# A change to a kernel

A Trainium2 kernel in Tile. Each change is traced through the code before it is run; then its result is given, and at the end why.

## The inputs

The reference program's inputs, by name, type and shape:

~~~text
L0_attn_x: float32 [8, 1024, 512]
L0_attn_W1: float32 [512, 3072]
L0_attn_b1: float32 [3072]
L0_attn_W2: float32 [1024, 512]
L0_attn_b2: float32 [512]
L0_attn_init_h: float32 [1024]
L0_ffn_gate_w: float32 [512, 32]
L0_ffn_shared_gate_w: float32 [512, 1024]
L0_ffn_shared_up_w: float32 [512, 1024]
L0_ffn_shared_down_w: float32 [1024, 512]
L0_ffn_routed_gate_w: float32 [32, 512, 1024]
L0_ffn_routed_up_w: float32 [32, 512, 1024]
L0_ffn_routed_down_w: float32 [32, 1024, 512]
~~~

## The kernel

This version passes the check below. Parts that the changes do not touch are left out, as marked.

~~~python
from contextlib import ExitStack
import concourse.bass as bass
import concourse.tile as tile
from concourse import mybir
from concourse.masks import make_identity
from concourse._compat import with_exitstack
FP = mybir.dt.float32
I32 = mybir.dt.int32
AF = mybir.ActivationFunctionType
ALU = mybir.AluOpType
AX = mybir.AxisListType
ET = mybir.EngineType
DRAM = bass.MemoryType.DRAM
PSUM = bass.MemoryType.PSUM
P = 128
T = 512
NT = T // P
C = 384
CT = C // P
WIDTHS = (
    376, 352, 336, 320, 320, 312, 304, 296, 296, 296, 288, 280, 280, 280, 272, 272,
    272, 264, 264, 264, 256, 256, 248, 248, 248, 240, 240, 240, 232, 232, 224, 224,
)
EPS = 1e-5
# ... lines 25 to 42 left out
):
    nc = tc.nc
    B, S, H = x.shape
    N = B * S
    DI = init_h.shape[0]
    E, _, I = rgate_w.shape
    KH = H // P
    NJ = DI // P
    NI = I // P
    NTILE = N // P
    NCHUNK = N // T
    CPS = S // T
    assert len(WIDTHS) == E and max(WIDTHS) <= C and list(WIDTHS) == sorted(WIDTHS, reverse=True)
    KOV = -(-(N - WIDTHS[-1]) // C)
    least = [sum(w + 1 for w in WIDTHS[E - m :]) for m in range(1, E + 1)]
    MAXOV = max(m + 1 + (N - n) // C for m, n in enumerate(least) if n <= N)
    NCOL = (E + MAXOV) * CT
    xf = x.rearrange("b s h -> (b s) h")
    of = out.rearrange("b s h -> (b s) h")
    const = ctx.enter_context(tc.tile_pool(name="const", bufs=1))
    dram = ctx.enter_context(tc.tile_pool(name="dram", bufs=1, space=DRAM))
    rec1 = dram.tile([N + 1, H], FP, name="rec1")
    rec2 = dram.tile([N + 1, 3 * H], FP, name="rec2")
    def work(name):
        return pools["work"].tile([P, 512], FP, tag="w", name=name)
    pools = {}
    ident = const.tile([P, P], FP, name="ident")
    make_identity(nc, ident)
    ones = const.tile([P, P], FP, name="ones")
    nc.vector.memset(ones, 1.0)
    upper = const.tile([P, P], FP, name="upper")
# ... lines 74 to 77 left out
    def iota(name, n, step, base, cm=0):
        ti = const.tile([P, n], I32, name=name + "_i", tag="iota_i")
        nc.gpsimd.iota(ti, pattern=[[step, n]], base=base, channel_multiplier=cm)
        tf = const.tile([P, n], FP, name=name)
        nc.vector.tensor_copy(tf, ti)
        return tf
    NIO = max(NCOL, P)
# ... lines 85 to 87 left out
    wid = const.tile([P, E], FP, name="wid")
# ... lines 89 to 91 left out
    mhalf = const.tile([P, NT], FP, name="mhalf")
    nc.vector.memset(mhalf, -0.5)
    gw = const.tile([P, KH, E], FP, name="gw")
    nc.sync.dma_start(out=gw, in_=gate_w.rearrange("(k p) e -> p k e", p=P))
    b2b = const.tile([P, H], FP, name="b2b")
    nc.sync.dma_start(out=b2b, in_=b2.unsqueeze(0).to_broadcast([P, H]))
    carry = const.tile([P, NJ], FP, name="carry")
    rank = const.tile([P, NTILE], FP, name="rank")
    emax = const.tile([P, NTILE], FP, name="emax")
    idx = const.tile([P, NCOL], I32, name="idx")
    ovexp = const.tile([P, MAXOV], I32, name="ovexp")
    nov = const.tile([P, 1], I32, name="nov")
    eid = const.tile([P, E], I32, name="eid")
    def expert(where):
        e = nc.values_load(
            where, engines=[ET.SP], min_val=0, max_val=E - 1,
            skip_runtime_bounds_check_because="the numbers of experts, or a count of them, clamped",
        )
        return [w[bass.ds(e, 1)].rearrange("o a b -> (o a) b") for w in (rgate_w, rup_w, rdown_w)]
    class Chunk:
        def __init__(self, alloc, alloc_w, name, cols, width, w_src):
            self.alloc, self.alloc_w, self.name, self.w_src = alloc, alloc_w, name, w_src
            self.width = width
            self.tiles = [
                (t, min(P, width - t * P), cols[t]) for t in range(-(-width // P))
            ]
        def weights(self):
            self.wt = []
            for tag, src, k in zip("gud", self.w_src(), (KH, KH, NI)):
                w = self.alloc_w([P, KH * I], f"{self.name}_w{tag}")
                w = w.rearrange("p (k f) -> p k f", k=k)
                nc.sync.dma_start(out=w, in_=src.rearrange("(k p) f -> p k f", p=P))
                self.wt.append(w)
        def _gather(self, rec, width, tag):
            rows = []
            for t, n, col in self.tiles:
                r = self.alloc([P, width], tag, f"{self.name}_{tag}_{t}")
                nc.gpsimd.indirect_dma_start(
                    out=r[:n, :], out_offset=None, in_=rec[:, :],
                    in_offset=bass.IndirectOffsetOnAxis(ap=col[:n, :], axis=0),
                )
                rows.append(r)
            return rows
        def gather_in(self):
            self.xs = self._gather(rec1, H, "xs")
        def gather_rest(self):
            self.rest = self._gather(rec2, 3 * H, "rest")
        def transpose(self, t):
            if t >= len(self.tiles):
                return
            n = self.tiles[t][1]
            if t == 0:
                self.xsT = self.alloc([P, KH, C], "xsT", f"{self.name}_xsT")
            ps = work(f"{self.name}_tp{t}")
            for k in range(KH):
                nc.tensor.transpose(
                    ps[:, k * P : k * P + n], self.xs[t][:n, k * P : (k + 1) * P], ident[:n, :n]
                )
            nc.vector.tensor_copy(
                self.xsT[:, :, t * P : t * P + n],
                ps.rearrange("p (k q) -> p k q", k=KH)[:, :, :n],
            )
        def compute(self, between):
            wg, wu, wd = self.wt
            xsT, alloc, name, W = self.xsT, self.alloc, self.name, self.width
            accs = [pools["acc"].tile([P, H], FP, tag="acc", name=f"{name}_acc{m}") for m in range(KH)]
            def down(j, h):
                for m in range(KH):
                    nc.tensor.matmul(
                        accs[m][:, :W], lhsT=wd[:, j, m * P : (m + 1) * P], rhs=h[:, :W],
                        start=(j == 0), stop=(j == NI - 1),
                    )
            last = None
            for j in range(NI):
                g = work(f"{name}_g{j}")
                u = work(f"{name}_u{j}")
                for o, w in ((g, wg), (u, wu)):
                    for k in range(KH):
                        nc.tensor.matmul(
                            o[:, :W], lhsT=w[:, k, j * P : (j + 1) * P], rhs=xsT[:, k, :W],
                            start=(k == 0), stop=(k == KH - 1),
# ... lines 173 to 177 left out
                nc.vector.tensor_tensor(h[:, :W], sig[:, :W], u[:, :W], ALU.mult)
                if last is not None:
                    down(*last)
                last = (j, h)
# ... lines 182 to 185 left out
            for m in range(KH):
                nc.scalar.copy(self.yT[:, m, :W], accs[m][:, :W])
        def finish(self, t):
            if t >= len(self.tiles):
                return
            _, n, col = self.tiles[t]
            name, alloc, r = self.name, self.alloc, self.rest[t]
            ps = work(f"{name}_tb{t}")
            for m in range(KH):
                nc.tensor.transpose(
                    ps[:n, m * P : (m + 1) * P], self.yT[:, m, t * P : t * P + n], ident
                )
            z = alloc([P, H], "z", f"{name}_z{t}")
            nc.vector.tensor_tensor(z[:n, :], ps[:n, :], r[:n, 2 * H :], ALU.add)
            s = alloc([P, H], "s", f"{name}_s{t}")
            nc.scalar.activation(s[:n, :], z[:n, :], AF.Sigmoid)
            nc.vector.tensor_tensor(z[:n, :], z[:n, :], s[:n, :], ALU.mult)
            nc.vector.tensor_tensor(z[:n, :], z[:n, :], r[:n, H : 2 * H], ALU.mult)
            nc.vector.tensor_tensor(z[:n, :], z[:n, :], r[:n, :H], ALU.add)
            nc.gpsimd.indirect_dma_start(
                out=of[:, :], out_offset=bass.IndirectOffsetOnAxis(ap=col[:n, :], axis=0),
                in_=z[:n, :], in_offset=None, bounds_check=N - 1, oob_is_err=False,
            )
    NW = 7
    turn = iter(range(3 * E))
    def alloc_w(shape, name):
        i = next(turn) % NW
        return pools["wa" if i < 4 else "wb"].tile(shape, FP, tag=f"w{i}", name=name)
    def alloc2(shape, tag, name):
        bufs = {"xs": 2 * CT, "xsT": 2, "sig": 2, "h": 3, "z": 3, "s": 2, "yT": 2, "rest": CT + 1}
        pool = pools["in" if tag in ("xs", "xsT") else "by"]
        return pool.tile(shape, FP, tag=tag, name=name, bufs=bufs[tag])
    chunks = [
        Chunk(
            alloc2, alloc_w, f"e{e}", [idx[:, e * CT + t : e * CT + t + 1] for t in range(CT)],
            WIDTHS[e], lambda e=e: expert(eid[0:1, e : e + 1]),
        )
        for e in range(E)
    ]
    KINDS = "fihgu"
    NP = DI // (2 * P)
    JC = NP * len(KINDS)
    SC = 7 * JC
    NJOB = NCHUNK * JC
    HT = T // 2
    KQ = KH // 2
    cols = {
        "f": (W1, DI), "i": (W1, 2 * DI), "h": (W1, 0), "g": (sgate_w, 0), "u": (sup_w, 0),
    }
    sdram = [dram.tile([P, 4 * KQ * P], FP, name=f"sdram{q}") for q in range(JC)]
    c1 = ExitStack()
    wd = c1.enter_context(tc.tile_pool(name="wd", bufs=1))
    hp = c1.enter_context(tc.tile_pool(name="hp", bufs=11))
    xp = c1.enter_context(tc.tile_pool(name="xp", bufs=6))
    op = c1.enter_context(tc.tile_pool(name="op", bufs=2))
    sm = c1.enter_context(tc.tile_pool(name="sm", bufs=2))
    one = c1.enter_context(tc.tile_pool(name="one", bufs=1))
    ps_u = c1.enter_context(tc.tile_pool(name="ps_u", bufs=1, space=PSUM))
    pools["work"] = c1.enter_context(tc.tile_pool(name="ps_p", bufs=1, space=PSUM))
    cj = ExitStack()
    jp = cj.enter_context(tc.tile_pool(name="jp", bufs=2, side="right"))
    ps_b = cj.enter_context(tc.tile_pool(name="ps_b", bufs=3, space=PSUM, side="right"))
    ps_c = cj.enter_context(tc.tile_pool(name="ps_c", bufs=2, space=PSUM, side="right"))
    ps_a = cj.enter_context(tc.tile_pool(name="ps_a", bufs=1, space=PSUM, side="right"))
    now = 0
    steps = {}
    def at(slot, what, *args):
        assert slot >= now
        steps.setdefault(slot, []).append(lambda: what(*args))
    xnTs = {}
    class Prep:
        def __init__(self, c):
            self.c = c
            self.xs = {}
        def load(self, t):
            i = self.c * NT + t
            x_t = xp.tile([P, H], FP, tag="x", name=f"x{i}")
            nc.sync.dma_start(out=x_t, in_=xf[i * P : (i + 1) * P, :])
            self.xs[t] = x_t
        def stats(self, t):
            i = self.c * NT + t
            if t == 0:
                self.mv = sm.tile([P, NT, 2], FP, tag="mv", name=f"mv{self.c}")
            st = sm.tile([P, 6], FP, tag="st", name=f"st{i}")
            nc.vector.bn_stats(st, self.xs[t])
            nc.vector.bn_aggr(self.mv[:, t, :], st)
            nc.sync.dma_start(out=rec2[i * P : (i + 1) * P, :H], in_=self.xs[t])
            if t == NT - 1:
                self.rs = sm.tile([P, NT], FP, tag="rs", name=f"rs{self.c}")
                nc.vector.tensor_scalar(self.rs, self.mv[:, :, 1], EPS, None, ALU.add)
                nc.gpsimd.tensor_tensor(self.rs, self.rs, mhalf, ALU.pow)
        def normal(self, t):
            nc.vector.tensor_scalar(
                self.xs[t], self.xs[t], self.mv[:, t, 0:1], self.rs[:, t : t + 1],
                ALU.subtract, ALU.mult,
            )
        def transpose(self, t):
            if t == 0:
                xnTs[self.c] = jp.tile([P, KH, T], FP, tag="xnT", name=f"xnT{self.c}")
            tp = work(f"tp{self.c * NT + t}")
            for k in range(KH):
                nc.tensor.transpose(
                    tp[:, k * P : (k + 1) * P], self.xs[t][:, k * P : (k + 1) * P], ident
                )
            nc.scalar.copy(
                xnTs[self.c][:, :, t * P : (t + 1) * P],
                tp.rearrange("p (k q) -> p k q", k=KH),
            )
        def router(self):
            lgp = work(f"lgp{self.c}")
            for k in range(KH):
                nc.tensor.matmul(
                    lgp[:E, :], lhsT=gw[:, k, :], rhs=xnTs[self.c][:, k, :],
                    start=(k == 0), stop=(k == KH - 1),
                )
            self.lgT = xp.tile([E, T], FP, tag="x", name=f"lgT{self.c}")
            nc.scalar.copy(self.lgT, lgp[:E, :])
        def logits(self):
            self.ps = work(f"lgt{self.c}")
            for t in range(NT):
                nc.tensor.transpose(
                    self.ps[:, t * E : (t + 1) * E], self.lgT[:, t * P : (t + 1) * P],
                    ident[:E, :E],
                )
        def choose(self):
            c = self.c
            lg = self.ps[:, : NT * E].rearrange("p (t e) -> p t e", t=NT)
            self.top = top = sm.tile([P, NT], FP, tag="top", name=f"top{c}")
            nc.vector.tensor_reduce(top, lg, AX.X, ALU.max)
            oh = sm.tile([P, NT, E], FP, tag="oh", name=f"oh{c}")
            nc.vector.tensor_tensor(
                oh, lg, top.unsqueeze(2).to_broadcast([P, NT, E]), ALU.is_equal
            )
            nc.vector.tensor_tensor(
                oh, oh, desc.unsqueeze(1).to_broadcast([P, NT, E]), ALU.mult
            )
            nc.vector.tensor_reduce(emax[:, c * NT : (c + 1) * NT], oh, AX.X, ALU.max)
        def score(self):
            self.sc = sm.tile([P, NT], FP, tag="sc", name=f"sc{self.c}")
            nc.scalar.activation(self.sc, self.top, AF.Sigmoid)
        def scale(self, t):
            i = self.c * NT + t
            xn = self.xs.pop(t)
            nc.vector.tensor_scalar(xn, xn, self.sc[:, t : t + 1], None, ALU.mult)
            at(now + 2, lambda: nc.sync.dma_start(out=rec1[i * P : (i + 1) * P, :], in_=xn))
        def plan(self, g):
            for t in range(NT):
                at(g + 2 + 2 * t, self.load, t)
                at(g + (12, 14, 17, 19)[t], self.stats, t)
                at(g + (47, 49, 52, 54)[t], self.normal, t)
                at(g + (51, 53, 56, 58)[t], self.transpose, t)
                at(g + (116, 118, 121, 123)[t], self.scale, t)
            at(g + 66, self.router)
            at(g + 78, self.logits)
            at(g + 81, self.choose)
            at(g + 108, self.score)
    first = Prep(0)
    for t in range(NT):
        first.load(t)
    vrow = const.tile([4 * NJ, P], FP, name="vrow")
    nc.sync.dma_start(out=vrow[0 : 3 * NJ, :], in_=b1.rearrange("(c p) -> c p", p=P))
    nc.sync.dma_start(out=vrow[3 * NJ :, :], in_=init_h.rearrange("(c p) -> c p", p=P))
    natural = {}
    def load(n):
        q = n % JC
        src, base = cols[KINDS[q % 5]]
        base += q // 5 * 2 * P
        w = natural[n] = jp.tile([P, KH, 2 * P], FP, tag="nat", name=f"nat{n}", bufs=4)
        nc.sync.dma_start(
            out=w, in_=src[:, base : base + 2 * P].rearrange("(k p) f -> p k f", p=P)
        )
    for n in range(3):
        load(n)
    zrow = op.tile([1, H], FP, tag="o", name="zrow")
    nc.vector.memset(zrow, 0.0)
    nc.gpsimd.dma_start(out=rec1[N : N + 1, :], in_=zrow)
    for q in range(3):
        nc.gpsimd.dma_start(out=rec2[N : N + 1, q * H : (q + 1) * H], in_=zrow)
    w2, sd = (wd.tile([P, NJ, H], FP, name=nm) for nm in ("w2", "sd"))
    def load_out(w, src):
        nc.sync.dma_start(out=w, in_=src.rearrange("(k p) f -> p k f", p=P))
    def blocks(n):
        w = natural[n]
        return [w[:, k : k + KQ, m : m + P] for m in (0, P) for k in (0, KQ)]
    sums = {}
    def sum_tile(n):
        sums[n] = jp.tile([P, 4, KQ, P], FP, tag="sums", name=f"sums{n}", bufs=3)
    def combine(n, q):
        if q == 0:
            sum_tile(n)
        s = sums[n]
        A11, A12, A21, A22 = blocks(n)
        if q == 0:
            nc.gpsimd.tensor_tensor(s[:, 0], A21, A22, ALU.add)
        elif q == 1:
            nc.vector.tensor_tensor(s[:, 1], s[:, 0], A11, ALU.subtract)
        elif q == 3:
            nc.vector.tensor_tensor(s[:, 3], A12, s[:, 1], ALU.subtract)
        else:
            nc.gpsimd.tensor_tensor(s[:, 2], A11, A21, ALU.subtract)
    def save(n):
        nc.sync.dma_start(
            out=sdram[n % JC][:, :], in_=sums[n].rearrange("p s k f -> p (s k f)")
        )
    def fetch(n):
        sum_tile(n)
        nc.sync.dma_start(
            out=sums[n].rearrange("p s k f -> p (s k f)"), in_=sdram[n % JC][:, :]
        )
    for n in range(NJOB):
        if n >= 3:
            at(7 * (n - 2) + 2, load, n)
        if n >= 2 * JC:
            at(7 * (n - 2) + 4, fetch, n)
        elif n:
            for q, s in ((0, 1), (1, 3), (3, 4), (2, 5)):
                at(7 * (n - 1) + s, combine, n, q)
        if n // JC == 1:
            at(7 * n, save, n)
    for slot, w, src in ((30, w2, W2), (60, sd, sdown_w)):
        at(slot, load_out, w, src)
    tsum = {}
    def t_sum(c, q):
        b = xnTs[c]
        B11, B12, B21, B22 = (
            b[:, k : k + KQ, m : m + HT] for k in (0, KQ) for m in (0, HT)
        )
        o = jp.tile([P, KQ, HT], FP, tag=f"t{q}", name=f"t{q}_{c}", bufs=1)
        l, r = {
            1: lambda: (B12, B11), 2: lambda: (B22, tsum[c, 1]),
            3: lambda: (B22, B12), 4: lambda: (B21, tsum[c, 2]),
        }[q]()
        nc.vector.tensor_tensor(o, l, r, ALU.subtract)
        tsum[c, q] = o
    for c in range(1, NCHUNK):
        for q, s in ((1, -5), (2, -2), (3, 3), (4, 8)):
            at(SC * c + s, t_sum, c, q)
    outs, banks = {}, {}
    def multiply(name, n):
        c, q = divmod(n, JC)
        p, kind = q // 5, KINDS[q % 5]
        A11, A12, A21, A22 = blocks(n)
        S = sums.get(n)
        b = xnTs[c]
        def B(k, m):
            return b[:, k * KQ : (k + 1) * KQ, m * HT : (m + 1) * HT]
        lhs, rhs, bank = {
            "P1": lambda: (A11, B(0, 0), "b"),
            "P2": lambda: (A12, B(1, 0), "a"),
            "P3": lambda: (S[:, 3], B(1, 1), "c"),
            "P4": lambda: (A22, tsum[c, 4], "b"),
            "P5": lambda: (S[:, 0], tsum[c, 1], "c"),
            "P6": lambda: (S[:, 1], tsum[c, 2], "b"),
            "P7": lambda: (S[:, 2], tsum[c, 3], "b"),
        }[name]()
        new = name in ("P1", "P2", "P5")
        if new:
            pool = {"a": ps_a, "b": ps_b, "c": ps_c}[bank]
            banks[n, bank] = pool.tile([P, 512], FP, tag=bank, name=f"{bank}{n}")
        ps = banks[n, bank][:, :HT]
        for k in range(KQ):
            nc.tensor.matmul(
                ps, lhsT=lhs[:, k, :], rhs=rhs[:, k, :],
                start=(new and k == 0), stop=(k == KQ - 1),
                skip_group_check=True,
            )
        def part(tag, bufs):
            o = jp.tile([P, HT], FP, tag=tag, name=f"{tag}{n}", bufs=bufs)
            outs[n, tag] = o
            return o
        def evict(o, block):
            if block is None or kind in "gu":
                nc.scalar.copy(o, ps)
            else:
                g = "hfi".index(kind)
                col = g * NJ + 2 * p + block
                nc.scalar.activation(o, ps, AF.Identity, bias=vec[:, col : col + 1])
        if name == "P1":
            outs[n] = jp.tile([P, 2, T], FP, tag="out", name=f"{kind}{c}_{p}", bufs=7)
            evict(part("p1", 2), 0)
            return
        o = outs[n]
        if name == "P2":
            nc.vector.tensor_tensor(o[:, 0, :HT], ps, outs.pop((n, "p1")), ALU.add)
        elif name == "P5":
            evict(part("p5", 3), None)
        elif name == "P6":
            evict(part("u2", 2), 0)
        elif name == "P3":
            nc.vector.tensor_tensor(o[:, 0, HT:], ps, outs.pop((n, "u2")), ALU.add)
        elif name == "P7":
            u3 = part("u3", 1)
            evict(u3, 1)
            nc.gpsimd.tensor_tensor(o[:, 1, HT:], outs.pop((n, "u3")), outs.pop((n, "p5")), ALU.add)
        elif name == "P4":
            evict(o[:, 1, :HT], 1)
            natural.pop(n)
    ORDER = (("P1", 0), ("P4", 2), ("P5", 0), ("P7", 1), ("P2", 0), ("P6", 0), ("P3", 0))
    rnn_h, ffn_h = {}, {}
    class Cell:
        def __init__(self, c, p, s):
            self.c, self.p, self.s = c, p, s
        def tmp(self, tag, bufs=2):
            return jp.tile([P, T], FP, tag=tag, name=f"{tag}{self.c}_{2 * self.p + self.s}", bufs=bufs)
        def low(self):
            n = JC * self.c + 5 * self.p
            self.f, self.i, self.h = (outs[n + q][:, self.s, :] for q in range(3))
            self.m = self.tmp("m")
            nc.vector.scalar_tensor_tensor(self.m, self.f, 0.0, self.i, ALU.min, ALU.min)
        def less(self):
            for v in (self.f, self.i):
                nc.gpsimd.tensor_tensor(v, self.m, v, ALU.subtract)
        def exp(self, v):
            v = getattr(self, v)
            nc.scalar.activation(v, v, AF.Exp)
        def weigh(self):
            for v in (self.i, self.f):
                nc.gpsimd.tensor_tensor(v, self.m, v, ALU.add)
        def negative(self):
            self.e = self.tmp("e")
            nc.scalar.activation(self.e, self.h, AF.Relu, scale=-1.0)
        def half(self):
            nc.scalar.activation(self.e, self.e, AF.Exp, scale=-1.0, bias=ln_half[:, 0:1])
        def value(self):
            nc.vector.scalar_tensor_tensor(self.h, self.h, 0.0, self.e, ALU.max, ALU.add)
        def total(self):
            self.d = self.tmp("d", 1)
            nc.vector.tensor_tensor(self.d, self.i, self.f, ALU.add)
        def spread(self):
            d, a, b = self.d, self.i, self.f
            nc.vector.scalar_tensor_tensor(d, self.e, 0.5, d, ALU.add, ALU.mult)
            nc.vector.scalar_tensor_tensor(a, self.e, 0.5, a, ALU.add, ALU.mult)
            nc.vector.tensor_tensor(b, b, self.h, ALU.mult)
        def invert(self):
            nc.vector.reciprocal(self.d, self.d)
        def divide(self, v):
            v = getattr(self, v)
            nc.vector.tensor_tensor(v, v, self.d, ALU.mult)
        def scan(self):
            c, p, s = self.c, self.p, self.s
            j = 2 * p + s
            if s == 0:
                rnn_h[c, p] = hp.tile([P, 2, T], FP, tag="h", name=f"h{c}_{p}")
            h = rnn_h[c, p][:, s, :]
            start = ginit if c % CPS == 0 else carry
            nc.vector.tensor_tensor_scan(
                h, self.i, self.f, start[:, j : j + 1], ALU.mult, ALU.add
            )
            if (c + 1) % CPS:
                nc.vector.tensor_copy(carry[:, j : j + 1], h[:, T - 1 : T])
        def plan(self, g):
            for slot, what in zip(
                ((15, 16, 18, 19, 20, 21, 22, 23, 24, 25, 26, 27, 30, 31, 32),
                 (24, 25, 28, 29, 30, 31, 31, 32, 34, 35, 36, 37, 40, 41, 42))[self.s],
                (self.low, self.less, (self.exp, "m"), (self.exp, "f"), (self.exp, "i"),
                 self.weigh, self.negative, self.half, self.value, self.total, self.spread,
                 self.invert, (self.divide, "i"), (self.divide, "f"), self.scan),
            ):
                at(g + slot, *(what if isinstance(what, tuple) else (what,)))
    class Hidden:
        def __init__(self, c, p):
            self.c, self.p = c, p
            self.n = JC * c + 5 * p + 3
        def sigmoid(self, s):
            if s == 0:
                self.sig = jp.tile([P, 2, T], FP, tag="sig", name=f"ssig{self.c}_{self.p}", bufs=1)
            nc.scalar.activation(self.sig[:, s, :], outs[self.n][:, s, :], AF.Sigmoid)
        def silu(self):
            nc.vector.tensor_tensor(self.sig, self.sig, outs[self.n], ALU.mult)
        def up(self):
            h = hp.tile([P, 2, T], FP, tag="h", name=f"sh{self.c}_{self.p}")
            nc.vector.tensor_tensor(h, self.sig, outs[self.n + 1], ALU.mult)
            ffn_h[self.c, self.p] = h
        def plan(self, g):
            at(g + 37, self.sigmoid, 0)
            at(g + 38, self.sigmoid, 1)
            at(g + 43, self.silu)
            at(g + 45, self.up)
    for c in range(NCHUNK):
        if c + 1 < NCHUNK:
            Prep(c + 1).plan(SC * c)
        for p in range(NP):
            g = SC * c + 7 * 5 * p
            Cell(c, p, 0).plan(g)
            Cell(c, p, 1).plan(g)
            Hidden(c, p).plan(g)
    def put_out(i, half, o, bias):
        if bias is not None:
            nc.gpsimd.tensor_tensor(o, o, bias, ALU.add)
        at(now + 2, lambda: nc.sync.dma_start(
            out=rec2[i * P : (i + 1) * P, (half + 1) * H : (half + 2) * H], in_=o
        ))
    def project_out():
        for c in range(NCHUNK):
            for half, (w, hs, bias) in enumerate(((w2, rnn_h, b2b), (sd, ffn_h, None))):
                for t in range(NT):
                    i = c * NT + t
                    acc = ps_u.tile([P, H], FP, tag="u", name=f"acc{half}_{i}")
                    for j in range(NJ):
                        nc.tensor.matmul(
                            acc, lhsT=hs[c, j // 2][:, j % 2, t * P : (t + 1) * P],
                            rhs=w[:, j, :], start=(j == 0), stop=(j == NJ - 1),
                        )
                        if j == NJ - 1:
                            o = op.tile([P, H], FP, tag="o", name=f"o{half}_{i}")
                            nc.scalar.copy(o, acc)
                            at(now + 1, put_out, i, half, o, bias)
                        yield
    class Dispatch:
        G = 16
        def big(self, shape, name):
            return xp.tile(shape, FP, tag="x", name=name)
        def bc(self, ap, n):
            return ap.unsqueeze(2).to_broadcast([P, ap.shape[1], n])
        def rep(self, ap, n):
            return ap.unsqueeze(1).to_broadcast([P, n, ap.shape[1]])
        run = None
        oos = []
        def ranks(self, q):
            G = self.G
# ... lines 606 to 610 left out
            prev = self.big([P, G, E], f"prev{q}")
            if self.run is None:
                nc.vector.memset(prev[:, 0, :], 0.0)
            else:
                nc.vector.tensor_copy(prev[:, 0, :], self.run)
            for i in range(1, G):
# ... lines 617 to 619 left out
            self.run = sm.tile([P, E], FP, name=f"run{q}", tag="run")
            nc.vector.tensor_tensor(self.run, prev[:, G - 1, :], oh[:, G - 1, :], ALU.add)
            ps = work(f"bef{q}")
            nc.tensor.matmul(
                ps, lhsT=upper, rhs=oh.rearrange("p t e -> p (t e)"), start=True, stop=False
            )
            nc.tensor.matmul(
                ps, lhsT=ones, rhs=prev.rearrange("p t e -> p (t e)"), start=False, stop=True
            )
            nc.vector.tensor_tensor(
                prev, ps.rearrange("p (t e) -> p t e", t=G), oh, ALU.mult
            )
            nc.vector.tensor_reduce(rank[:, q : q + G], prev, AX.X, ALU.add)
        def places(self):
            one, bc, rep, big = self.one, self.bc, self.rep, self.big
            ps = work("cps")
            nc.tensor.matmul(ps[:, :E], lhsT=ones, rhs=self.run, start=True, stop=True)
            self.cnt = cnt = one.tile([P, E], FP, name="cnt")
            nc.vector.tensor_copy(cnt, ps[:, :E])
            key = one.tile([P, E], FP, name="key")
            nc.vector.scalar_tensor_tensor(key, cnt, float(E), desc, ALU.mult, ALU.add)
            self.pos = pos = one.tile([P, E], FP, name="pos")
            self.we = one.tile([P, E], FP, name="we")
            ee = one.tile([P, E], FP, name="ee")
            HE = E // 2
# ... lines 645 to 659 left out
        def further(self):
            one, bc, rep, big = self.one, self.bc, self.rep, self.big
            rest = one.tile([P, E], FP, name="left")
            nc.vector.tensor_tensor(rest, self.cnt, self.we, ALU.subtract)
            extra = one.tile([P, E], FP, name="extra")
            HE = E // 2
# ... lines 666 to 669 left out
            incl = one.tile([P, E], FP, name="incl")
            nc.vector.tensor_tensor_scan(incl, ones[:, :E], extra, 0.0, ALU.mult, ALU.add)
            nc.vector.tensor_copy(nov, incl[:, E - 1 : E])
            oe = one.tile([P, MAXOV], FP, name="oe")
            HO = MAXOV // 2
# ... lines 675 to 680 left out
            self.far = far = one.tile([P, E], FP, name="far")
# ... lines 682 to 684 left out
            self.near = near = one.tile([P, E], FP, name="near")
            nc.vector.scalar_tensor_tensor(near, self.pos, 512.0, self.we, ALU.mult, ALU.add)
        def slots(self):
            bc, rep, big, one, G = self.bc, self.rep, self.big, self.one, self.G
            near = one.tile([P, NTILE], FP, name="nears")
            far = one.tile([P, NTILE], FP, name="fars")
# ... lines 691 to 697 left out
            def integer(name, src, op, by):
                i = one.tile([P, NTILE], I32, name=name + "_i", tag="int", bufs=2)
                nc.vector.tensor_scalar(i, src, by, None, op)
                f = one.tile([P, NTILE], FP, name=name)
                nc.vector.tensor_copy(f, i)
                return f
            both = one.tile([P, NTILE], I32, name="both")
# ... lines 705 to 713 left out
            slot = one.tile([P, NTILE], I32, name="slot")
            nc.vector.tensor_copy(slot, far)
            self.col = integer("col", slot, ALU.logical_shift_right, 7)
            self.lo = integer("lo", slot, ALU.bitwise_and, P - 1)
        def row(self, i):
            oo = self.big([P, P + NCOL], f"oo{i}")
            nc.vector.tensor_scalar(
                oo[:, :P], iot[:, :P], self.lo[:, i : i + 1], None, ALU.is_equal
            )
            nc.vector.tensor_scalar(
                oo[:, P:], iot[:, :NCOL], self.col[:, i : i + 1], tokm[:, i : i + 1],
                ALU.is_equal, ALU.mult,
            )
            self.oos.append(oo)
        def enter(self, i):
            if i == 0:
                self.tab = work("tab")
            oo = self.oos.pop(0)
            nc.tensor.matmul(
                self.tab[:, :NCOL], lhsT=oo[:, :P], rhs=oo[:, P:],
                start=(i == 0), stop=(i == NTILE - 1),
            )
            if i == NTILE - 1:
                nc.vector.tensor_scalar(idx, self.tab[:, :NCOL], float(N), None, ALU.add)
    for t in range(NT):
        first.stats(t)
    for t in range(NT):
        first.normal(t)
        first.transpose(t)
    vps = work("vps")
    nc.tensor.transpose(vps[:, : 4 * NJ], vrow, ident[: 4 * NJ, : 4 * NJ])
    vec = const.tile([P, 4 * NJ], FP, name="vec")
    nc.vector.tensor_copy(vec, vps[:, : 4 * NJ])
    bias_h, bias_f, bias_i = (vec[:, g * NJ : (g + 1) * NJ] for g in range(3))
    h0 = vec[:, 3 * NJ :]
    ginit = const.tile([P, NJ], FP, name="ginit")
    ge = const.tile([P, NJ], FP, name="ge")
    nc.vector.tensor_scalar(ge, h0, 0.0, None, ALU.min)
    nc.scalar.activation(ge, ge, AF.Exp)
    nc.vector.tensor_scalar(ginit, ge, 1.0, None, ALU.add)
    nc.vector.reciprocal(ginit, ginit)
    nc.vector.tensor_tensor(ge, ge, ginit, ALU.mult)
    nc.vector.scalar_tensor_tensor(ginit, h0, 0.0, ge, ALU.max, ALU.add)
    ln_half = const.tile([P, 1], FP, name="ln_half")
    nc.vector.memset(ln_half, -0.6931471805599453)
    for q in (0, 1, 3, 2):
        combine(0, q)
    for q in range(1, 5):
        t_sum(0, q)
    at(2, first.router)
    at(6, first.logits)
    at(9, first.choose)
    at(38, first.score)
    for t in range(NT):
        at(43 + t, first.scale, t)
    d = Dispatch()
    d.one = one
    GC = d.G // NT
    for q in range(NCHUNK // GC - 1):
        at(SC * GC * (q + 1) - 13, d.ranks, q)
    last = SC * (NCHUNK - 1)
    for slot, what in (
        (12, lambda: d.ranks(NCHUNK // GC - 1)), (18, d.places), (47, d.further), (53, d.slots),
    ):
        at(last + slot, what)
    early = 24
    for i in range(early):
        slot = last + (82 + i // 2 if i < 12 else 114 + (i - 12) // 2)
        at(slot, d.row, i)
        at(slot + 3, d.enter, i)
    fill = project_out()
    LAG = SC + 12
    END = SC * NCHUNK + 12
    filled = 0
    for now in range(END):
        name, back = ORDER[now % 7]
        n = now // 7 - back
        if 0 <= n < NJOB:
            multiply(name, n)
        for step in steps.pop(now, ()):
            step()
        while filled < (now + 1 - LAG) * 2 * NT * NJ // SC:
            next(fill)
            filled += 1
    cj.close()
    c2 = ExitStack()
    pools["wa"] = c2.enter_context(
        tc.tile_pool(name="wa", bufs=1, side="right", reuse_waits="tile")
    )
    pools["in"] = c2.enter_context(
        tc.tile_pool(name="in2", bufs=2, side="right", reuse_waits="tile")
    )
    ps_w = ctx.enter_context(
        tc.tile_pool(name="ps_w", bufs=4, space=PSUM, side="right", reuse_waits="tile")
    )
    chunks[0].weights()
    rows, entered = early, early
    for k, _ in enumerate(fill):
        now += 1
        for step in steps.pop(now, ()):
            step()
        while rows < NTILE and rows < entered + 4:
            d.row(rows)
            rows += 1
        if k >= 2 and entered < NTILE:
            d.enter(entered)
            entered += 1
            if entered == NTILE:
                pools["work"] = ps_w
                chunks[0].gather_in()
        t = k - (2 * NT * NJ - 1 - CT)
        if 0 <= t < CT:
            chunks[0].transpose(t)
    while steps:
        now += 1
        for step in steps.pop(now, ()):
            step()
    c1.close()
    pools["acc"] = ctx.enter_context(
        tc.tile_pool(name="ps_acc", bufs=4, space=PSUM, reuse_waits="tile")
    )
    with ExitStack() as c3:
        pools["wb"] = c3.enter_context(tc.tile_pool(name="wb", bufs=1, reuse_waits="tile"))
        pools["by"] = c3.enter_context(tc.tile_pool(name="by", bufs=2, reuse_waits="tile"))
        chunks[1].weights()
        chunks[1].gather_in()
        for e, chunk in enumerate(chunks):
            chunk.gather_rest()
            between = {j: [] for j in range(NI)}
            for t in range(CT):
                if e:
                    between[1 + t].append(lambda t=t: chunks[e - 1].finish(t))
                if e + 1 < E:
                    between[4 + t].append(lambda t=t: chunks[e + 1].transpose(t))
            if e + 2 < E:
                between[6] += [chunks[e + 2].weights, chunks[e + 2].gather_in]
            chunk.compute(between)
        for t in range(CT):
            chunks[-1].finish(t)
    c2.close()
    with tc.tile_pool(name="wo", bufs=3) as wo, tc.tile_pool(name="so", bufs=3) as so:
# ... lines 855 to 858 left out
        with tc.For_i(0, n, 1) as i:
            ci = so.tile([P, CT], I32, tag="ci", name="ci")
            nc.vector.tensor_copy(ci, idx[:, bass.ds(i * CT + E * CT, CT)])
            def alloc(shape, tag, name):
                return so.tile(shape, FP, tag=tag, name=name)
            chunk = Chunk(
                alloc, lambda shape, name: wo.tile(shape, FP, tag="w", name=name), "ov", [ci[:, t : t + 1] for t in range(CT)], C,
                lambda: expert(ovexp[0:1, bass.ds(i, 1)]),
            )
            chunk.weights()
# ... lines 869 to 875 left out
_INS = [
# ... lines 877 to 880 left out
_OUTS = [((8, 1024, 512), "float32")]
def kernel(**inputs):
# ... lines 883 to 889 left out
    for name in _INS:
        a = _np.ascontiguousarray(inputs[name])
        arrays[f"in_{name}_dram"] = a
        args.append(nc.dram_tensor(f"in_{name}_dram", a.shape, _mybir.dt.from_np(a.dtype), kind="ExternalInput").ap())
    for i, (shape, dtype) in enumerate(_OUTS):
        dt = _mybir.dt.from_np(_np.dtype(dtype))
        args.append(nc.dram_tensor(f"out_{i}_dram", shape, dt, kind="ExternalOutput").ap())
# ... lines 897 to 902 left out
~~~

## The check

Each version is built for the chip and then run in the instruction-level simulator with its race detector on. The run must end, and the outputs must be finite and agree with the reference within bounds. A version can fail by a data race, a semaphore race, a deadlock, NaN or inf, wrong values, a read of memory that it has not written, or a refusal by the build. The simulator fills memory that was never written with NaN and refuses most reads of bytes that still belong to an earlier tile. Tile gives a tile its slot at its first write; tiles of one tag take their slots in the order in which the code first writes them, while other ready work may be reordered; a deadlock over slots is found when the kernel is built.

## Change 1, to the kernel above

~~~diff
--- before.py
+++ after.py
@@ -190,6 +190,7 @@
                 return
             _, n, col = self.tiles[t]
             name, alloc, r = self.name, self.alloc, self.rest[t]
+            nc.vector.tensor_tensor(r[:n, H : 2 * H], r[:n, H : 2 * H], b2b[:n, :], ALU.add)
             ps = work(f"{name}_tb{t}")
             for m in range(KH):
                 nc.tensor.transpose(
@@ -234,10 +235,9 @@
     }
     sdram = [dram.tile([P, 4 * KQ * P], FP, name=f"sdram{q}") for q in range(JC)]
     c1 = ExitStack()
-    wd = c1.enter_context(tc.tile_pool(name="wd", bufs=1))
-    hp = c1.enter_context(tc.tile_pool(name="hp", bufs=11))
-    xp = c1.enter_context(tc.tile_pool(name="xp", bufs=6))
-    op = c1.enter_context(tc.tile_pool(name="op", bufs=2))
+    hp = c1.enter_context(tc.tile_pool(name="hp", bufs=10))
+    xp = c1.enter_context(tc.tile_pool(name="xp", bufs=5))
+    op = c1.enter_context(tc.tile_pool(name="op", bufs=1))
     sm = c1.enter_context(tc.tile_pool(name="sm", bufs=2))
     one = c1.enter_context(tc.tile_pool(name="one", bufs=1))
     ps_u = c1.enter_context(tc.tile_pool(name="ps_u", bufs=1, space=PSUM))
@@ -245,8 +245,7 @@
     cj = ExitStack()
     jp = cj.enter_context(tc.tile_pool(name="jp", bufs=2, side="right"))
     ps_b = cj.enter_context(tc.tile_pool(name="ps_b", bufs=3, space=PSUM, side="right"))
-    ps_c = cj.enter_context(tc.tile_pool(name="ps_c", bufs=2, space=PSUM, side="right"))
-    ps_a = cj.enter_context(tc.tile_pool(name="ps_a", bufs=1, space=PSUM, side="right"))
+    ps_x = cj.enter_context(tc.tile_pool(name="ps_x", bufs=1, space=PSUM, side="right"))
     now = 0
     steps = {}
     def at(slot, what, *args):
@@ -330,8 +329,9 @@
             at(now + 2, lambda: nc.sync.dma_start(out=rec1[i * P : (i + 1) * P, :], in_=xn))
         def plan(self, g):
             for t in range(NT):
-                at(g + 2 + 2 * t, self.load, t)
-                at(g + (12, 14, 17, 19)[t], self.stats, t)
+                late = 16 if g == 0 else 0
+                at(g + 2 + 2 * t + late, self.load, t)
+                at(g + (12, 14, 17, 19)[t] + late, self.stats, t)
                 at(g + (47, 49, 52, 54)[t], self.normal, t)
                 at(g + (51, 53, 56, 58)[t], self.transpose, t)
                 at(g + (116, 118, 121, 123)[t], self.scale, t)
@@ -356,14 +356,11 @@
         )
     for n in range(3):
         load(n)
-    zrow = op.tile([1, H], FP, tag="o", name="zrow")
+    zrow = op.tile([1, H], FP, tag="o", name="zrow", bufs=4)
     nc.vector.memset(zrow, 0.0)
     nc.gpsimd.dma_start(out=rec1[N : N + 1, :], in_=zrow)
     for q in range(3):
         nc.gpsimd.dma_start(out=rec2[N : N + 1, q * H : (q + 1) * H], in_=zrow)
-    w2, sd = (wd.tile([P, NJ, H], FP, name=nm) for nm in ("w2", "sd"))
-    def load_out(w, src):
-        nc.sync.dma_start(out=w, in_=src.rearrange("(k p) f -> p k f", p=P))
     def blocks(n):
         w = natural[n]
         return [w[:, k : k + KQ, m : m + P] for m in (0, P) for k in (0, KQ)]
@@ -402,8 +399,6 @@
                 at(7 * (n - 1) + s, combine, n, q)
         if n // JC == 1:
             at(7 * n, save, n)
-    for slot, w, src in ((30, w2, W2), (60, sd, sdown_w)):
-        at(slot, load_out, w, src)
     tsum = {}
     def t_sum(c, q):
         b = xnTs[c]
@@ -440,8 +435,11 @@
         }[name]()
         new = name in ("P1", "P2", "P5")
         if new:
-            pool = {"a": ps_a, "b": ps_b, "c": ps_c}[bank]
-            banks[n, bank] = pool.tile([P, 512], FP, tag=bank, name=f"{bank}{n}")
+            if bank == "b":
+                ps = ps_b.tile([P, 512], FP, tag="b", name=f"b{n}")
+            else:
+                ps = ps_x.tile([P, 512], FP, tag=f"x{(n + (bank == 'a')) % 2}", name=f"{bank}{n}")
+            banks[n, bank] = ps
         ps = banks[n, bank][:, :HT]
         for k in range(KQ):
             nc.tensor.matmul(
@@ -569,28 +567,127 @@
             Cell(c, p, 0).plan(g)
             Cell(c, p, 1).plan(g)
             Hidden(c, p).plan(g)
-    def put_out(i, half, o, bias):
-        if bias is not None:
-            nc.gpsimd.tensor_tensor(o, o, bias, ALU.add)
-        at(now + 2, lambda: nc.sync.dma_start(
+    HC = H // 2
+    UNIT = ("P1", "P2", "P6", "P5", "P7", "P3", "P4")
+    tdram = {}
+    def out_block(half, k, m):
+        w = (W2, sdown_w)[half].rearrange("(q k p) f -> p q k f", k=2, p=P)
+        return w[:, :, k, m * HC : (m + 1) * HC]
+    def out_tile(name):
+        return op.tile([P, NP, HC], FP, tag="wo", name=name, bufs=3)
+    def out_load(half):
+        blks = []
+        for k in range(2):
+            for m in range(2):
+                w = hp.tile([P, NP, HC], FP, tag="h", name=f"wo{half}_{k}{m}")
+                nc.sync.dma_start(out=w, in_=out_block(half, k, m))
+                blks.append(w)
+        out_blks[half] = blks
+    out_blks = {}
+    def out_sum(half, q):
+        B11, B12, B21, B22 = out_blks[half][:4]
+        l, r = {
+            1: lambda: (B12, B11), 3: lambda: (B22, B12),
+            2: lambda: (B22, out_blks[half][4]), 4: lambda: (B21, out_blks[half][5]),
+        }[q]()
+        o = out_tile(f"ot{half}_{q}")
+        nc.gpsimd.tensor_tensor(o, l, r, ALU.subtract)
+        if q in (1, 2):
+            out_blks[half].append(o)
+        d = tdram[half, q] = dram.tile([P, NP * HC], FP, name=f"tdram{half}_{q}")
+        at(now + 3, lambda: nc.sync.dma_start(out=d[:, :], in_=o.rearrange("p q f -> p (q f)")))
+    for half in range(2):
+        at(16 + 40 * half, out_load, half)
+        for k, q in enumerate((1, 2, 4, 3)):
+            at(28 + 40 * half + 4 * k, out_sum, half, q)
+    units = [(c, half, q) for c in range(NCHUNK) for half in range(2) for q in range(2)]
+    out_w, out_s = {}, {}
+    out_next = iter([(u, name) for u in units for name in UNIT])
+    def out_fetch():
+        u, name = next(out_next, (None, None))
+        if u is None:
+            return
+        half = u[1]
+        o = out_w[u, name] = out_tile(f"w{name}_{half}")
+        if name in ("P1", "P2", "P3"):
+            k, m = {"P1": (0, 0), "P2": (1, 0), "P3": (1, 1)}[name]
+            nc.sync.dma_start(out=o, in_=out_block(half, k, m))
+        else:
+            q = {"P5": 1, "P6": 2, "P7": 3, "P4": 4}[name]
+            nc.sync.dma_start(out=o.rearrange("p q f -> p (q f)"), in_=tdram[half, q][:, :])
+    HALF = 2 * P
+    def out_part(c, half, p):
+        h = (rnn_h, ffn_h)[half][c, p]
+        return [h[:, k, m * HALF : (m + 1) * HALF] for m in range(2) for k in range(2)]
+    def out_combine(c, half, q, p):
+        if p == 0:
+            out_s[q] = op.tile([P, NP, HALF], FP, tag=f"s{q}", name=f"s{q}_{c}_{half}")
+        A11, A12, A21, A22 = out_part(c, half, p)
+        o = out_s[q][:, p, :]
+        eng, l, r, op_ = {
+            1: lambda: (nc.gpsimd, A21, A22, ALU.add),
+            2: lambda: (nc.vector, out_s[1][:, p, :], A11, ALU.subtract),
+            3: lambda: (nc.gpsimd, A11, A21, ALU.subtract),
+            4: lambda: (nc.vector, A12, out_s[2][:, p, :], ALU.subtract),
+        }[q]()
+        eng.tensor_tensor(o, l, r, op_)
+    for c in range(NCHUNK):
+        g = SC * (c + 1)
+        fast = c == NCHUNK - 1
+        for k, q in enumerate((1, 2, 3, 4)):
+            for p in range(NP):
+                j = 4 * k + p
+                at(g + 9 + (j // 2 if fast else j), out_combine, c, 0, q, p)
+                at(g + (33 + j // 2 if fast else 56 + j), out_combine, c, 1, q, p)
+    def store_out(o, i, half):
+        nc.sync.dma_start(
             out=rec2[i * P : (i + 1) * P, (half + 1) * H : (half + 2) * H], in_=o
-        ))
+        )
     def project_out():
-        for c in range(NCHUNK):
-            for half, (w, hs, bias) in enumerate(((w2, rnn_h, b2b), (sd, ffn_h, None))):
-                for t in range(NT):
-                    i = c * NT + t
-                    acc = ps_u.tile([P, H], FP, tag="u", name=f"acc{half}_{i}")
-                    for j in range(NJ):
-                        nc.tensor.matmul(
-                            acc, lhsT=hs[c, j // 2][:, j % 2, t * P : (t + 1) * P],
-                            rhs=w[:, j, :], start=(j == 0), stop=(j == NJ - 1),
-                        )
-                        if j == NJ - 1:
-                            o = op.tile([P, H], FP, tag="o", name=f"o{half}_{i}")
-                            nc.scalar.copy(o, acc)
-                            at(now + 1, put_out, i, half, o, bias)
-                        yield
+        for n, u in enumerate(units):
+            c, half, q = u
+            chain, side = (
+                ps_u.tile([P, 512], FP, tag=f"u{(n + k) % 2}", name=f"u{k}_{n}") for k in range(2)
+            )
+            i = [c * NT + q, c * NT + q + 2]
+            o = [op.tile([P, H], FP, tag="o", name=f"o{half}_{j}", bufs=4) for j in i]
+            part = {}
+            def evict(name, ps, bufs=1):
+                t = part[name] = op.tile([P, HC], FP, tag="e" + name, name=f"{name}_{n}", bufs=bufs)
+                nc.scalar.copy(t, ps)
+            for name in UNIT:
+                w = out_w.pop((u, name))
+                ps = (side if name in ("P2", "P5", "P3") else chain)[:, :HC]
+                for p in range(NP):
+                    if name in ("P1", "P2", "P4"):
+                        lhs = out_part(c, half, p)[{"P1": 0, "P2": 1, "P4": 3}[name]]
+                    else:
+                        lhs = out_s[{"P5": 1, "P6": 2, "P7": 3, "P3": 4}[name]][:, p, :]
+                    nc.tensor.matmul(
+                        ps, lhsT=lhs[:, q * P : (q + 1) * P], rhs=w[:, p, :],
+                        start=(p == 0 and name in ("P1", "P2", "P5")), stop=(p == NP - 1),
+                        skip_group_check=True,
+                    )
+                    if p == NP - 1:
+                        if name == "P1":
+                            evict("p1", ps)
+                        elif name == "P2":
+                            nc.vector.tensor_tensor(o[0][:, :HC], ps, part["p1"], ALU.add)
+                        elif name == "P6":
+                            evict("u2", ps)
+                        elif name == "P5":
+                            evict("p5", ps)
+                        elif name == "P7":
+                            evict("u3", ps)
+                            nc.gpsimd.tensor_tensor(o[1][:, HC:], part["u3"], part["p5"], ALU.add)
+                        elif name == "P3":
+                            nc.vector.tensor_tensor(o[0][:, HC:], ps, part["u2"], ALU.add)
+                            at(now + 2, store_out, o[0], i[0], half)
+                        else:
+                            nc.scalar.copy(o[1][:, :HC], ps)
+                            at(now + 2, store_out, o[1], i[1], half)
+                        out_fetch()
+                    yield
     class Dispatch:
         G = 16
         def big(self, shape, name):
@@ -763,9 +860,9 @@
     at(2, first.router)
     at(6, first.logits)
     at(9, first.choose)
-    at(38, first.score)
+    at(12, first.score)
     for t in range(NT):
-        at(43 + t, first.scale, t)
+        at(13 + t, first.scale, t)
     d = Dispatch()
     d.one = one
     GC = d.G // NT
@@ -782,9 +879,17 @@
         at(slot, d.row, i)
         at(slot + 3, d.enter, i)
     fill = project_out()
-    LAG = SC + 12
+    PER = len(UNIT) * NP * 2
     END = SC * NCHUNK + 12
     filled = 0
+    def due(slot):
+        c, s = divmod(slot, SC)
+        if c == 0:
+            return 0
+        part = min(max(s - 11, 0) / 54, 1) + min(max(s - 66, 0) / 70, 1)
+        return int((2 * (c - 1) + part) * PER)
+    for k in range(3):
+        at(SC - 12 + 2 * k, out_fetch)
     for now in range(END):
         name, back = ORDER[now % 7]
         n = now // 7 - back
@@ -792,7 +897,7 @@
             multiply(name, n)
         for step in steps.pop(now, ()):
             step()
-        while filled < (now + 1 - LAG) * 2 * NT * NJ // SC:
+        while filled < due(now):
             next(fill)
             filled += 1
     cj.close()
@@ -808,22 +913,27 @@
     )
     chunks[0].weights()
     rows, entered = early, early
-    for k, _ in enumerate(fill):
-        now += 1
+    TAIL = 48
+    for k in range(TAIL):
+        now = END + k
         for step in steps.pop(now, ()):
             step()
-        while rows < NTILE and rows < entered + 4:
-            d.row(rows)
-            rows += 1
-        if k >= 2 and entered < NTILE:
+        for _ in range(2 * PER * k // TAIL, 2 * PER * (k + 1) // TAIL):
+            next(fill)
+        for _ in range(1 if k < 4 else 2):
+            if rows < NTILE and rows < entered + 4:
+                d.row(rows)
+                rows += 1
+        if k >= 2 and entered < rows:
             d.enter(entered)
             entered += 1
             if entered == NTILE:
                 pools["work"] = ps_w
                 chunks[0].gather_in()
-        t = k - (2 * NT * NJ - 1 - CT)
-        if 0 <= t < CT:
+        t = k - (TAIL - CT)
+        if t >= 0:
             chunks[0].transpose(t)
+    assert entered == NTILE
     while steps:
         now += 1
         for step in steps.pop(now, ()):
~~~

### Trace

1. The hunks, in order.
 - `finish`: adds `b2b` into `r[:n, H : 2 * H]`.
 - Pools: `wd` goes; `hp` 11→10, `xp` 6→5, `op` 2→1 by default.
 - PSUM: `ps_c` and `ps_a` become `ps_x`, tags x0 and x1.
 - `Prep.plan`: chunk 1's loads and stats move 16 slots later.
 - `zrow` gets `bufs=4`; `w2`, `sd`, `load_out` go.
 - `multiply`: banks a and c alternate over x0/x1.
 - Output projection: seven block products, with tags wo, s1–s4, o, ep1, eu2, ep5, eu3 in `op`, u0/u1 in `ps_u`, and DRAM `tdram`.
 - `first.score` and `first.scale` move to slots 12 and 13–16.
 - `LAG` becomes `due`; the tail becomes 48 steps.

2. Sizes. H=512, N=8192, KH=4, NTILE=64, NCHUNK=16. `j = 4 * k + p` and `due`'s 136 fit NP=4: DI=1024, JC=20, SC=140, PER=7·4·2=56. END=2252.

3. Space. Removed: `wd` 2·8·512·4 = 32 KiB, `hp` 4 KiB, `xp` at least 2 KiB. `op` goes from 4 KiB to o 8 + wo 12 + s 16 + e 4 = 40 KiB. Net about −2 KiB. PSUM in the loop: u0,u1 (2) + work 1 + b 3 + x0,x1 (2) = 8 banks. After `cj.close()`: 3 + `ps_w` 4 = 7; after `c1.close()`: 4 + 4. Both memories fit.

4. Algebra. `out_part` lists m, then k, so A12 is tokens 0–255 of the k=1 slab and A21 is tokens 256–511 of k=0. `"(q k p) f -> p q k f"` gives row q·256+k·128+p, which matches j=2p+s in `rnn_h[c, p][:, s]`. P2 pairs A12 with (1,0), P3 pairs S4 with (1,1), and P4 pairs A22 with T4=B21−T2. The chain bank holds P1, P1+P6=u2, +P7=u3, +P4=C21. The side bank holds P2, read into C11=P2+p1; P5 restarts it, p5 is evicted, and P3 adds to it, giving C12=P5+P3+u2. C22=u3+p5. Output rows are c·NT+q and c·NT+q+2. The products agree.

5. Accumulation flags. Does one group clear another's bits? The Trainium skill's PSUM page says the start clears the whole 2 KiB bank in the quadrants written. Chain and side lie in different banks, because u{n%2} and u{(n+1)%2} differ and each has one buffer. P5's start on the side bank comes after the add that reads P2, an access to the same tile that Tile orders. P6, P7 and P4 have start False on columns that P1 set. In `multiply`, P5 of n is on x{n%2} and P2 of n on x{(n+1)%2}, also distinct. P5 of n+1 reuses the bank of P2 of n, read at slot 7n+4, before slot 7n+9. Closed.

6. Operands. GpSimd takes A21+A22, A11−A21, the weight differences and u3+p5; u3 and p5 are `op` tiles in SBUF, so no GpSimd operand is in PSUM. VectorE has one PSUM input in P2 and P3. Matmul columns are 256, within a bank. All start at partition 0.

7. `hp`, ten slots. Slot 16 writes four wo0 tiles; h0_0 at 32, sh0_0 at 45, four wo1 at 56: ten live at most. wo0's last read is at slot 40 and wo1's at 80, so h0_1 (67), sh0_1 (80), h0_2 (102), sh0_2 (115), h0_3 (137), sh0_3 (150) fit slots from the free pool. Then h1_0 (172) and sh1_0 (185) make ten. h1_1 comes at 207; `due(205)` has s=65, part 1, so 56 steps are done and h0_* have had their last read. The next four reach ten at 255 (sh1_2). h1_3 comes at 277; `due(276)` is 112, so sh0_* are free. The pattern repeats each chunk.

8. `s1`–`s4`, one buffer each, and the Python name `out_s[q]`. Could half 1 replace a tile still needed? s1 of half 1 is made at s=56; the last P5 of half 0 is step 43, and (54−11)·56/54=44.6, so it is issued at s=54. s3 is made at 64, with P7 done at 58; s4 at 68, with P3 done at 62. Next chunk starts at g+9, after 136. In the last chunk s1 of half 1 is at 2273; step 43 falls at k=18 (112·19//48=44), slot 2270. s3: 2277 against 2272. s4: 2279 against 2274. Writers precede readers: in the last chunk P6 of half 1 starts at step 64, k=27, slot 2279, while S2 ended at 2276. Closed.

9. `wo`, three buffers. Sums at 28, 32, 36, 40 are stored three slots later, and T1, T2 are last read at 32 and 36. Half 1 ends its stores at 83. Three fetches come at 128, 130, 132; the first product is due at 152. Each product's last matmul precedes its `out_fetch()`, so one slot is always being given up. `tdram` is stored before it is fetched, a DRAM tile under the same key. `o` has four buffers; a store follows two slots after the last write.

10. `xp`, five slots. x0–x3 plus lgT (slot 2) make five; lgT ends at 6. `first.scale` at 13–16 follows score at 12 and choose at 9, and stores at 15–18. Loads of chunk 1 at 18–24 thus find slots, and stats at 28–35 precede normal at 47. Later chunks hold four x tiles plus lgT.

11. `d.row` at last+82..84 makes six `oo` tiles before `enter(0)` at last+85. Is that a deadlock with five slots? `row(5)` waits for the release of oo0, which needs only `enter(0)`: a matmul on row 0 and the `tab` bank. Nothing in that chain needs row 5, and other ready work may go first. The original code also had loads in order ahead of the releases they waited for (x5 at slot 4, lgT released at 6). No cycle.

12. Tail. After slot 2251 `due` gives 2·15·56=1680 of 1792; the tail issues the other 112. Entries run one per k from k=2: 24..63 end at k=41, so the assert holds, the gather is issued there and the transposes at 45–47. The last stores go to 2301, in `while steps`, before `gather_rest`.

13. Bias. Half 0 is stored at columns H:2H, where `finish` adds `b2b`, before the multiply that reads them. The overflow chunk uses the same method. `put_out`'s bias is gone, so it is added once.

14. Left out: lines in `ranks`, `places`, `further`, `slots` may hold several `big` tiles; their count is not visible.

15. Forecast: no fault is found. The riskiest new access is the reuse of `hp` at slot 207, closed by `while filled < due(now):` reaching 56 at slot 205. What remains is `xp` with five slots under the unseen dispatch lines. The version should pass.

Verdict before the run: it passes the check (chance of passing: 82 in 100).

### Result

The version passed the check. It also gave the right result on a Trainium2 chip.

## Why change 1 passed

A near version deadlocked:

~~~text
DeadlockException: Deadlock detected!
Tile lgT0_302 (needed by I-303, InstTensorCopy from kernel.py::301) is waiting for a slot of tag 'x' of pool 'xp' (bufs=5); all of that tag's slots are held by x0_183, x1_185, x2_187, x3_189, x4_295.
Tile nat24_1529 (needed by I-1530, InstDMACopy from kernel.py::353) is waiting for a slot of tag 'nat' of pool 'jp' (bufs=4); all of that tag's slots are held by nat20_1282, nat21_1339, nat22_1398, nat23_1457.
Tile sums23_1514 (needed by I-1515, InstTensorTensor from kernel.py::375) is waiting for a slot of tag 'sums' of pool 'jp' (bufs=3); all of that tag's slots are held by sums20_1331, sums21_1388, sums22_1445.
[cut]
~~~

From that version to this one:

~~~diff
--- before.py
+++ after.py
@@ -330,6 +330,7 @@
         def plan(self, g):
             for t in range(NT):
-                at(g + 2 + 2 * t, self.load, t)
-                at(g + (12, 14, 17, 19)[t], self.stats, t)
+                late = 16 if g == 0 else 0
+                at(g + 2 + 2 * t + late, self.load, t)
+                at(g + (12, 14, 17, 19)[t] + late, self.stats, t)
                 at(g + (47, 49, 52, 54)[t], self.normal, t)
                 at(g + (51, 53, 56, 58)[t], self.transpose, t)
@@ -860,7 +861,7 @@
     at(6, first.logits)
     at(9, first.choose)
-    at(38, first.score)
+    at(12, first.score)
     for t in range(NT):
-        at(43 + t, first.scale, t)
+        at(13 + t, first.scale, t)
     d = Dispatch()
     d.one = one
~~~

The tight place is tag `x` of `xp`, cut from six buffers to five, at the start of the slot loop. `x0` to `x3` fill four slots until `scale` and the `rec1` store after it. That `scale` needs `score`, hence `choose`, `logits` and `lgT0`, so the fifth slot must go to `lgT0`. `late = 16 if g == 0 else 0` secures this: `first.router` writes `lgT0` at slot 2, and `x4` is first written at slot 18, after `logits` at 6 has read `lgT0`. With `score` at 12 and `scale` at 13 to 16, the stores fall at 15 to 18, so `x5` to `x7` at 20 to 24 find slots too.

The near version loaded `x4` at slot 2. `plan` registers that load before `at(2, first.router)`, so `x4` took the fifth slot. The message shows it: `lgT0` waits while `x0` to `x3` and `x4` hold all five. Their releases wait on `lgT0`, directly or through chunk 1. The `nat24` and `sums23` waits are likely the pile-up behind it. The earlier kernel had the same load order; its sixth buffer protected it. The rule, from the message and the stated slot rule: tiles of a tag take slots in code order of first write. Either hunk alone was not run.

The trace in hindsight. The forecast was right. Step 10 decided it: five live tiles with `lgT` at slot 2, `x4` not before 18, stores at 15 to 18. The recounts agree, among them `due(205)` = 56, `due(276)` = 112, 1680 of 1792 before the tail, and the last entry at k=41. Step 15 ranks the `hp` reuse at slot 207 as riskiest; the near version shows the narrow place was `xp`, which the step kept only as a residual doubt. Step 10 did not ask what a load of `x4` at slot 2 would do. Step 14's open count in the unprinted dispatch lines is settled by the pass, as is step 11's question about six `oo` tiles in five slots.

To carry over. When a shared tag loses a buffer, list first writes in code order, including the order of calls registered for the same slot, and check that no later load takes the slot needed by a tile on which the older holders' releases depend.
